# A change to a kernel

A Trainium2 kernel in raw Bass. Each change is traced through the code before it is run; then its result is given, and at the end why.

## The inputs

From the reference program:

~~~python
kernel_name = 'mk_adaln_ffn_d2_seqx_r4_64c977'
~~~

The reference program's inputs, by name, type and shape:

~~~text
x: float32 [64, 64, 256]
cond_1024: float32 [64, 256]
L0_cond_WQ_w: float32 [256, 1024]
L0_cond_WQ_b: float32 [1024]
L0_cond_WK_w: float32 [256, 1024]
L0_cond_WK_b: float32 [1024]
L0_cond_WV_w: float32 [256, 1024]
L0_cond_WV_b: float32 [1024]
L0_cond_WO_w: float32 [1024, 256]
L0_cond_WO_b: float32 [256]
L0_ffn_g_info: float32 [12, 2, 256]
L0_ffn_W_qkv: float32 [256, 768]
L0_ffn_W_proj: float32 [256, 256]
L0_ffn_b_proj: float32 [256]
L1_cond_Wx: float32 [256, 256]
L1_cond_Wh: float32 [256, 256]
L1_cond_b: float32 [256]
L1_ffn_router_w: float32 [256, 8]
L1_ffn_router_b: float32 [8]
L1_ffn_w1: float32 [8, 256, 1024]
L1_ffn_b1: float32 [8, 1024]
L1_ffn_w2: float32 [8, 1024, 256]
L1_ffn_b2: float32 [8, 256]
L1_ffn_ow1: float32 [256, 1024]
L1_ffn_ob1: float32 [1024]
L1_ffn_ow2: float32 [1024, 256]
L1_ffn_ob2: float32 [256]
~~~

## The kernel

This version passes the check below. Parts that the changes do not touch are left out, as marked.

~~~python
from contextlib import ExitStack
import numpy as np
import concourse.bass as bass
from concourse import mybir
ALU = mybir.AluOpType
ACT = mybir.ActivationFunctionType
F32 = mybir.dt.float32
F32R = mybir.dt.float32r
BF16 = mybir.dt.bfloat16
U32 = mybir.dt.uint32
X = mybir.AxisListType.X
P = 128
B, L, D = 64, 64, 256
KT = D // P
# ... lines 15 to 22 left out
E, CAP, HID = 8, 320, 1024
FT = HID // P
STEPS2 = L // 2
XROWS = E * CAP
NEG = -1.0e30
CAPT = [(0, 128), (128, 128), (256, 64)]
def shape_constants():
    p = np.arange(P)
    ident = np.eye(P, dtype=np.float32)
    band = np.full((P, 2, W0), NEG, np.float32)
# ... lines 33 to 40 left out
    band = band.reshape(P, -1)
    head8 = (p[:, None] // HD1 == np.arange(8)[None]).astype(np.float32)
    head16 = np.zeros((P, KT, H1), np.float32)
    for t in range(KT):
        head16[:, t, 8 * t:8 * t + 8] = head8
    same_head = (p[:, None] // HD1 == p[None] // HD1).astype(np.float32)
    same_seq = (p[:, None] // L == p[None] // L).astype(np.float32)
    key_diag = (p[:, None] % L == np.arange(L)[None]).astype(np.float32)
    tok_row = np.tile((np.arange(L) >= REG).astype(np.float32)[None], (P, 1))
    is_tok = ((p % L) >= REG).astype(np.float32)[:, None]
    par, b = p // B, p % B
    same_b = (b[:, None] == b[None]).astype(np.float32)
    drop = -same_b * ((par[:, None] == 1) | (par[None] == 0))
# ... lines 54 to 60 stand in the diff
    for name, a in parts.items():
        at[name] = (cols, a.shape[1])
        cols += a.shape[1]
    return np.concatenate(list(parts.values()), 1), at
def bc(ap, shape):
    return ap.unsqueeze(len(ap.shape)).broadcast_to(shape)
def build(nc, t, CONST_AT):
    with ExitStack() as outer:
        def sbuf(ctx, name, shape, dt=F32):
            return ctx.enter_context(nc.sbuf_tensor(name, shape, dt))
        def sem(ctx, name):
            return ctx.enter_context(nc.semaphore(name))
        consts = sbuf(outer, "consts", [P, sum(w for _, w in CONST_AT.values())])
        ident_h = sbuf(outer, "ident_h", [P, P], BF16)
        def const(name):
            o, w = CONST_AT[name]
            return consts[:, o:o + w]
# ... lines 78 to 86 stand in the diff
            qgblk = sbuf(outer, "qgblk", [P, KT, H1])
            sims = sbuf(outer, "sims", [P, PAIRS, 2 * H1])
            star_pass(nc, c, sbuf, sem, t, const, ident, ident_h, consts, qgblk, fq, fk, fv, sims, avw_d, xtab_d)
        x1T = sbuf(outer, "x1T", [P, KT, L, B])
        with ExitStack() as l0:
            key_bias = sbuf(l0, "key_bias", [P, PAIRS, L], BF16)
            reg_bias = sbuf(l0, "reg_bias", [P, PAIRS, 2, L], BF16)
            with ExitStack() as c:
# ... lines 95 to 101 stand in the diff
        with ExitStack() as l1:
            logits = sbuf(l1, "logits", [P, STEPS2, E])
# ... lines 104 to 113 stand in the diff
    wk = sbuf(c, "wk", [P, KT, H0 * HD0])
    wo = sbuf(c, "wo", [P, HT, D])
    wqkv = sbuf(c, "wqkv", [P, KT, 3 * D])
    bq, bk, bv = (sbuf(c, n, [P, HT]) for n in ("bq", "bk", "bv"))
    bo = sbuf(c, "bo", [P, KT])
    akT = sbuf(c, "akT", [P, HT, B])
# ... lines 120 to 128 left out
    avw_stored, rest_loaded = sem(c, "p_avw_stored"), sem(c, "p_rest_loaded")
    with ExitStack() as s:
        cond = sbuf(s, "cond", [B, D])
        condT = sbuf(s, "condT", [P, KT, B])
        avT = sbuf(s, "avT", [P, HT, B])
# ... lines 134 to 145 stand in the diff
            "p_g2_done", "p_gs_ps", "p_gs_root", "p_gs_inv", "p_gn_done", "p_pad_set"))
        block = s.enter_context(nc.Block())
        def column(name):
            return t[name].rearrange("(m p) -> p m", p=P)
        def rows(name):
            return t[name].rearrange("(k p) n -> p k n", p=P)
        loads = [
# ... lines 153 to 157 left out
            (rest_loaded, [(bq[:], column("L0_cond_WQ_b")), (bo[:], column("L0_cond_WO_b")),
                           (wq[:], rows("L0_cond_WQ_w")), (wqkv[:], rows("L0_ffn_W_qkv"))]),
        ]
        @block.sync
        def _(sp):
            for done, pieces in loads:
# ... lines 164 to 177 stand in the diff
            for k in range(KT):
                m = pe.transpose(pst[:, 0, k * B:(k + 1) * B], cond[:, k * P:(k + 1) * P], ident[0:B, 0:B])
            m.then_inc(condT_ps, 1)
            pe.wait_ge(condT_done, 1)
            for w, out, ready in ((wk, psa[:, 0], ak_ps), (wv, psa[:, 1], av_ps)):
                if w is wv:
                    pe.wait_ge(wv_loaded, 48)
                for n in range(HT):
                    for k in range(KT):
                        m = pe.matmul(out[:, n * B:(n + 1) * B], w[:, k, n * P:(n + 1) * P], condT[:, k],
                                      start=(k == 0), stop=(k == KT - 1))
                m.then_inc(ready, 1)
            pe.wait_ge(g2_done, 1)
            pe.matmul(pst[:, 1, 0:KT], const("same_head"), g2[:], start=True, stop=True).then_inc(gs_ps, 1)
            pe.wait_ge(av_done, 1)
            pe.wait_ge(wo_loaded, 16)
            for n in range(H0 // 2):
                if n >= 2:
                    pe.wait_ge(avw_done, n - 1)
                for a in range(2):
                    m = pe.matmul(psv[:, 2 * (n % 2) + a, 0:D], avT[64 * a:64 * a + 64, n],
                                  wo[64 * a:64 * a + 64, n], start=True, stop=True)
# ... lines 200 to 209 stand in the diff
            dve.wait_ge(condT_ps, 1)
            dve.tensor_copy(condT[:].rearrange("p k b -> p (k b)"), pst[:, 0, 0:KT * B]).then_inc(condT_done, 1)
            dve.wait_ge(ak_ps, 1)
            dve.tensor_tensor(akT[:], psa[:, 0].rearrange("p (m b) -> p m b", b=B), bc(bk[:], [P, HT, B]),
                              ALU.add).then_inc(ak_done, 1)
            dve.wait_ge(wv_loaded, 48)
            dve.tensor_tensor(g2[:], g[:], g[:], ALU.mult).then_inc(g2_done, 1)
            dve.wait_ge(av_ps, 1)
            dve.tensor_tensor(avT[:], psa[:, 1].rearrange("p (m b) -> p m b", b=B), bc(bv[:], [P, HT, B]),
                              ALU.add).then_inc(av_done, 1)
            dve.wait_ge(gs_root, 1)
            dve.reciprocal(g2[:], gn[:]).then_inc(gs_inv, 1)
            dve.wait_ge(gs_inv, 1)
            dve.tensor_tensor(gn[:], g2[:], g[:], ALU.mult).then_inc(gn_done, 1)
            dve.wait_ge(gn_done, 1)
            dve.tensor_tensor(qgblk[:], headones, bc(gn[:], [P, KT, H1]), ALU.mult)
            for n in range(H0 // 2):
                dve.wait_ge(avw_ps, n + 1)
                dve.tensor_copy(avw_rows[:, 2 * n:2 * n + 2], psv[:, 2 * (n % 2):2 * (n % 2) + 2, 0:D]).then_inc(avw_done, 1)
        @block.scalar
        def _(act):
            act.wait_ge(gs_ps, 1)
            act.activation(gn[:], pst[:, 1, 0:KT], ACT.Sqrt).then_inc(gs_root, 1)
    with ExitStack() as s:
# ... lines 234 to 247 left out
        S = {n: sem(s, "a_" + n) for n in names.split()}
        block = s.enter_context(nc.Block())
# ... lines 250 to 257 left out
        def _(sp):
            def load(i, first=False):
                if not first:
                    sp.wait_ge(S["xT_ps"], i)
                sp.dma_start(xrow[:], t["x"][bass.ds(i * 2, 2)].rearrange("b l d -> (b l) d")).then_inc(S["x_loaded"], 16)
                if first:
                    sp.wait_ge(avw_stored, 16)
                else:
                    sp.wait_ge(S["y_ps"], i)
                sp.dma_start(avw[:], avw_d[bass.ds(i * 2 * H0, 2 * H0)]).then_inc(S["avw_loaded"], 16)
            load(0, True)
            with sp.Fori(1, PAIRS) as i:
                load(i)
# ... lines 271 to 274 left out
        def _(pe):
            def turn_x(i):
                pe.wait_ge(S["x_loaded"], i * 16 + 16)
                for k in range(KT):
                    m = pe.transpose(bank[X_BANK][:, k * P:(k + 1) * P], xrow[:, k * P:(k + 1) * P], ident)
                m.then_inc(S["xT_ps"], 1)
# ... lines 281 to 300 left out
            def weights(i, last=False):
# ... lines 302 to 317 left out
                pe.transpose(bank[A_BANK][0:2 * H0, 0:P], acond[:], ident).then_inc(S["aT_ps"], 1)
# ... lines 319 to 347 left out
            def through_wo(i):
# ... lines 349 to 357 left out
                m.then_inc(S["y_ps"], 1)
# ... lines 359 to 366 left out
            def masked_qkv(i, last=False):
                pe.wait_ge(S["y_done"], i + 1)
# ... lines 369 to 388 left out
            pe.wait_ge(rest_loaded, 64)
# ... lines 390 to 421 left out
        def _(dve):
            def bias_out(i):
                for half in range(2):
                    dve.wait_ge(S["q_ps"], i * 2 + half + 1)
                    dve.tensor_tensor(qT[:, 4 * half:4 * half + 4], bank[Q_BANK[half]][:].rearrange("p (m n) -> p m n", n=P),
                                      bc(bq[:, 4 * half:4 * half + 4], [P, 4, P]), ALU.add).then_inc(S["q_done"], 1)
# ... lines 428 to 435 left out
            def softmax(i):
                for half in range(2):
# ... lines 438 to 442 left out
                    dve.tensor_tensor(prob4(half), slots(half),
                                      bc(half_of(mx, half).rearrange("p (n s) -> p n s", s=SPB), [P, 2, SPB, W0]),
                                      ALU.subtract).then_inc(S["sub_done"], 1)
# ... lines 446 to 462 left out
        def _(act):
# ... lines 464 to 522 left out
        def _(pool):
# ... lines 524 to 556 left out
def classes(nc, c, sbuf, sem, const, ident, sims, key_bias, reg_bias):
# ... lines 558 to 574 left out
    block = c.enter_context(nc.Block())
    @block.scalar
    def _(act):
        act.activation(root[:], sims[:, :, H1:2 * H1], ACT.Sqrt).then_inc(rooted, 1)
    @block.tensor
    def _(pe):
        pe.wait_ge(ext_done, 1)
        pe.transpose(ps_s[0:2, 0:P], ext[:], ident).then_inc(extT_ps, 1)
        pe.wait_ge(end_set, 1)
        pe.matmul(ps_s[:, P:P + 2], ones2[:], endrow[:], start=True, stop=True).then_inc(end_ps, 1)
        pe.wait_ge(diag_done, 1)
        for n in range(4):
            m = pe.matmul(ps[:, n], seq_h[:], diag[:, 8 * n:8 * n + 8].rearrange("p a b -> p (a b)"), start=True, stop=True)
        m.then_inc(key_ps, 1)
        for n in range(8):
            if n >= 1:
                pe.wait_ge(reg_done, n)
            for q in range(2):
                m = pe.matmul(ps_reg[:, q, 0:4 * L], first_h[:, q],
                              diag[:, 4 * n:4 * n + 4].rearrange("p a b -> p (a b)"), start=True, stop=True)
            m.then_inc(reg_ps, 1)
    @block.vector
    def _(dve):
# ... lines 598 to 644 left out
def masked_pass(nc, c, sbuf, sem, t, const, ident, ident_h, fq, fk, fv, key_bias, reg_bias, x1T, x1_d):
# ... lines 646 to 665 left out
    pr = c.enter_context(nc.psum_tensor("mpr", [P, 512], F32))
# ... lines 667 to 671 left out
    S = {n: sem(c, "m_" + n) for n in names.split()}
    block = c.enter_context(nc.Block())
    head8 = const("head8")
    sflat = score[:].rearrange("p n c -> p (n c)")[:, 0:NSLOT * L].rearrange("p (s k) -> p s k", k=L)
    @block.sync
    def _(sp):
        sp.dma_start(wp[:], t["L0_ffn_W_proj"].rearrange("(k p) n -> p k n", p=P)).then_inc(S["w_loaded"], 16)
        sp.dma_start(bp[:], t["L0_ffn_b_proj"].partition_broadcast(P)).then_inc(S["w_loaded"], 16)
        def step(i):
            sp.wait_ge(S["xb_done"], i)
            sp.dma_start(xrow[:], t["x"][bass.ds(i * 2, 2)].rearrange("b l d -> (b l) d")).then_inc(S["x_loaded"], 16)
            sp.wait_ge(S["x1_done"], i + 1)
            sp.dma_start(x1_d[bass.ds(i * 2, 2)].rearrange("b l d -> (b l) d"), x1[:]).then_inc(S["stored"], 16)
        step(0)
        with sp.Fori(1, PAIRS) as i:
            step(i)
        sp.wait_ge(S["stored"], 16 * PAIRS)
# ... lines 689 to 694 left out
    def _(pool):
# ... lines 696 to 707 left out
        def residual(i):
            pool.wait_ge(S["x_loaded"], i * 16 + 16)
            pool.wait_ge(S["x1_done"], i)
            pool.tensor_tensor(xb[:], xrow[:], bp[:], ALU.add).then_inc(S["xb_done"], 1)
# ... lines 712 to 730 left out
    def _(pe):
# ... lines 732 to 804 left out
    def _(dve):
# ... lines 806 to 811 left out
        def softmax_sub(i):
            dve.wait_ge(S["max_done"], i + 1)
            dve.wait_ge(S["prob_done"], i)
            dve.tensor_tensor(prob[:], sflat, bc(mx[:], [P, NSLOT, L]), ALU.subtract).then_inc(S["sub_done"], 1)
        def softmax_sum(i):
            dve.wait_ge(S["exp_done"], i + 1)
            dve.tensor_reduce(sm[:], prob[:], X, ALU.add).then_inc(S["sum_done"], 1)
            dve.wait_ge(S["sum_done"], i + 1)
            dve.reciprocal(sm[:], sm[:]).then_inc(S["inv_done"], 1)
        def registers(i):
# ... lines 822 to 828 left out
            dve.tensor_reduce(reg[:].rearrange("p k s r -> p (k s) r"), regh[:].rearrange("p n h r -> p n r h"), X,
                              ALU.add).then_inc(S["rsum_done"], 1)
# ... lines 831 to 833 left out
            dve.tensor_tensor(reg[:], reg[:], o, ALU.add).then_inc(S["radd_done"], 1)
            dve.wait_ge(S["radd_done"], i + 1)
            dve.tensor_scalar(o, reg[:], 0.5, None, ALU.mult).then_inc(S["reg_done"], 1)
        def residual(i):
            dve.wait_ge(S["x_ps"], i + 1)
            dve.wait_ge(S["xb_done"], i + 1)
            dve.wait_ge(S["x1T_ps"], i)
            dve.wait_ge(S["stored"], i * 16)
            dve.tensor_tensor(x1[:], px[:, 0:D], xb[:], ALU.add).then_inc(S["x1_done"], 1)
# ... lines 843 to 865 left out
    def _(act):
# ... lines 867 to 869 left out
        def queries(i):
            act.wait_ge(S["s_ps"], i)
            act.copy(kp[:], fk[:, :, bass.ds(i * P, P)]).then_inc(S["k_set"], 1)
            act.copy(q[:], fq[:, :, bass.ds(i * P, P)]).then_inc(S["q_set"], 1)
        def stage_v(i):
            act.wait_ge(S["r_ps"], i)
            act.copy(v[:], fv[:, bass.ds(i, 1)].rearrange("p a b -> p (a b)")).then_inc(S["v_set"], 1)
# ... lines 877 to 883 left out
        def weights(i):
            for n in range(3):
                act.wait_ge(S["pT_ps"], i * 3 + n + 1)
                w = 4 if n < 2 else 1
                act.copy(probT[:, 4 * n:4 * n + w].rearrange("p m n -> p (m n)"),
                         (pt[0], pt[1], pr)[n][:, 0:w * P]).then_inc(S["pT_done"], 1)
# ... lines 890 to 917 left out
        with act.Fori(2, PAIRS - 2) as i:
            step(i)
        step(PAIRS - 2, last=True)
        weights(PAIRS - 1)
# ... lines 922 to 928 stand in the diff
    rw = sbuf(c, "rw", [P, KT, E])
    rbias, ob2 = sbuf(c, "rbias", [P, E]), sbuf(c, "ob2", [P, D])
    cond = sbuf(c, "rcond", [B, D])
    h = [sbuf(c, f"h{u}", [P, KT, 2 * B]) for u in range(2)]
    hid = sbuf(c, "ohid", [P, FT, P])
    hid_hi, hid_lo = sbuf(c, "ohid_hi", [P, FT, P], F32R), sbuf(c, "ohid_lo", [P, FT, P], F32R)
    ow2_hi, ow2_lo = sbuf(c, "ow2_hi", [P, FT, D], F32R), sbuf(c, "ow2_lo", [P, FT, D], F32R)
    y = sbuf(c, "oy", [P, D])
    ph = [[c.enter_context(nc.psum_tensor(f"ph{u}{m}", [P, 512], F32)) for m in range(KT)] for u in range(2)]
# ... lines 938 to 947 stand in the diff
            (cond[:], t["cond_1024"]), (wx[:], t["L1_cond_Wx"].rearrange("(k p) n -> p k n", p=P)),
            (wh[:], t["L1_cond_Wh"].rearrange("(k p) n -> p k n", p=P)),
            (b[:], t["L1_cond_b"].rearrange("(m p) -> p m", p=P)),
        ]
        rest = [
            (ob1[:], t["L1_ffn_ob1"].rearrange("(m p) -> p m", p=P)),
            (rw[:], t["L1_ffn_router_w"].rearrange("(k p) n -> p k n", p=P)),
            (rbias[:], t["L1_ffn_router_b"].partition_broadcast(P)), (ob2[:], t["L1_ffn_ob2"].partition_broadcast(P)),
            (ow1[:], t["L1_ffn_ow1"].rearrange("(k p) n -> p k n", p=P)),
            (ow2[:], t["L1_ffn_ow2"].rearrange("(k p) n -> p k n", p=P)),
        ]
        for what, done in ((loads, "loaded"), (rest, "rest_loaded")):
# ... lines 960 to 971 stand in the diff
            for m in range(KT):
                for k in range(KT):
                    pe.matmul(ph[u][m][:, 0:P], wx[:, k, m * P:(m + 1) * P],
                              x1T[:, k, bass.ds(j * 2, 2)].rearrange("p t b -> p (t b)"),
                              start=(k == 0), stop=(k == KT - 1), skip_group_check=True)
        def step(j, u, par, first=False):
            src, o = (h[1 - u], B) if par == 0 else (h[u], 0)
            if first:
                pe.wait_ge(S["h0_done"], 1)
            else:
                pe.wait_ge(S["h_done"], j * 4 + 2 * par)
            for k in range(KT):
                for m in range(KT):
                    ins = pe.matmul(ph[u][m][:, par * B:(par + 1) * B], wh[:, k, m * P:(m + 1) * P], src[:, k, o:o + B],
                                    start=False, stop=True, skip_group_check=True)
                    if k == KT - 1:
                        ins.then_inc(S["h_ps"], 1)
        def mlp_up(j, u):
            pe.wait_ge(S["h_done"], j * 4 + 4)
            pe.wait_ge(S["hid_done"], j * 8)
            for half in range(2):
# ... lines 993 to 997 left out
                m.then_inc(S["hid_ps"], 1)
        def rows_and_logits(j, u):
            pe.wait_ge(S["row_done"], j)
            pe.wait_ge(S["logit_done"], j)
# ... lines 1002 to 1005 left out
            m.then_inc(S["row_ps"], 1)
        def mlp_down(j):
            pe.wait_ge(S["y_done"], j)
            pe.wait_ge(S["hi_done"], j + 1)
            pe.wait_ge(S["lo_done"], j + 1)
# ... lines 1011 to 1014 left out
            m.then_inc(S["y_ps"], 1)
        pe.wait_ge(S["loaded"], 64)
        for k in range(KT):
            m = pe.transpose(py[:, k * B:(k + 1) * B], cond[:, k * P:(k + 1) * P], ident[0:B, 0:B])
        m.then_inc(S["condT_ps"], 1)
# ... lines 1020 to 1030 left out
        pe.wait_ge(S["rest_loaded"], 96)
        pair(1, 1, True)
        pe.wait_ge(S["ow2_lo_done"], 1)
# ... lines 1034 to 1041 left out
    def _(act):
        act.wait_ge(S["loaded"], 64)
        act.wait_ge(S["condT_ps"], 1)
        act.copy(h[1][:, :, B:], py[:, 0:KT * B].rearrange("p (k b) -> p k b", b=B)).then_inc(S["h0_done"], 1)
        def split(j):
            act.wait_ge(S["hid_done"], j * 8 + 8)
            act.wait_ge(S["y_ps"], j)
            act.copy(hid_hi[:], hid[:]).then_inc(S["hi_done"], 1)
        def tanh(n, u):
            for par in range(2):
                for m in range(KT):
                    act.wait_ge(S["h_ps"], n * 8 + (4 * u + 2 * par + m + 1))
                    act.activation(h[u][:, m, par * B:(par + 1) * B], ph[u][m][:, par * B:(par + 1) * B], ACT.Tanh,
                                   bias=b[:, m:m + 1]).then_inc(S["h_done"], 1)
        tanh(0, 0)
        tanh(0, 1)
        act.wait_ge(S["rest_loaded"], 96)
        act.copy(ow2_hi[:], ow2[:]).then_inc(S["ow2_hi_done"], 1)
        split(0)
        with act.Fori(1, STEPS2 // 2) as n:
            for u in range(2):
                tanh(n, u)
                split(n * 2 + u - 1)
        split(STEPS2 - 1)
    @block.vector
    def _(dve):
        def two_steps(j):
            dve.wait_ge(S["lo_done"], j)
            for half in range(2):
                dve.wait_ge(S["hid_ps"], j * 2 + half + 1)
                for n in range(4):
                    f = 4 * half + n
# ... lines 1074 to 1080 stand in the diff
            dve.wait_ge(S["y_ps"], j)
            dve.wait_ge(S["hi_done"], j + 1)
# ... lines 1083 to 1090 stand in the diff
        dve.tensor_tensor(ow2_lo[:], ow2[:], ow2_hi[:].bitcast(F32), ALU.subtract).then_inc(S["ow2_lo_done"], 1)
        low(0)
        with dve.Fori(1, STEPS2) as j:
            two_steps(j)
            out(j - 1)
            low(j)
        out(STEPS2 - 1)
def load_expert(nc, eng, t, e, w1, w2, b1, loaded):
    eng.dma_start(w1, t["L1_ffn_w1"][bass.ds(e, 1)].rearrange("a (k p) n -> p (a k) n", p=P)).then_inc(loaded, 16)
# ... lines 1100 to 1140 stand in the diff
                     t["L1_ffn_b2"].rearrange("e d -> (e d)").partition_broadcast(P)).then_inc(S["b2_loaded"], 16)
        sp.wait_ge(S["scattered"], 16 * STEPS2)
# ... lines 1143 to 1157 stand in the diff
                sp.wait_ge(S["w1_lo"], e + 1)
                sp.wait_ge(S["w2_lo"], e + 1)
# ... lines 1160 to 1207 stand in the diff
        flat = "p j e -> p (j e)"
        pe.matmul(pxT[:, 0, 0:STEPS2 * E], const("same_b"), count[:].rearrange(flat), start=True, stop=False)
        pe.matmul(pxT[:, 0, 0:STEPS2 * E], const("drop"), hot[:].rearrange(flat), start=False, stop=False)
        pe.matmul(pxT[:, 0, 0:STEPS2 * E], const("before"),
                  count[:, STEPS2 - 1].unsqueeze(1).broadcast_to(big), start=False, stop=True).then_inc(S["rank_ps"], 1)
        pe.wait_ge(S["idx_done"], 1)
        def turn(e, n, u):
            pe.wait_ge(x_loaded[u], n * 32 + 32)
            pe.wait_ge(S["xT_lo"], e)
# ... lines 1217 to 1219 left out
            m.then_inc(S["xT_ps"], 1)
        def up(e, n, u):
            for part in ("xT_hi", "xT_lo", "w1_hi", "w1_lo"):
                pe.wait_ge(S[part], e + 1)
            for f in range(FT):
                pe.wait_ge(S["hid_act"] if f % 2 == 0 else S["hid_dve"], e * 4 + max(f // 2 - 1, 0))
                for k in range(KT):
                    hi, lo = w1_hi[:, k, f * P:(f + 1) * P], w1_lo[:, k, f * P:(f + 1) * P]
                    pe.matmul(phid[f % 4][:, 0:CAP], lo, xT_hi[:, k], start=(k == 0), stop=False)
                    pe.matmul(phid[f % 4][:, 0:CAP], hi, xT_lo[:, k], start=False, stop=False)
                    m = pe.matmul(phid[f % 4][:, 0:CAP], hi, xT_hi[:, k], start=False, stop=(k == KT - 1))
                m.then_inc(S["hid_ps"], 1)
        def down(e, u):
# ... lines 1233 to 1239 stand in the diff
                        pe.wait_ge(S["hid_hi"], e * FT + f + 1)
                        pe.wait_ge(S["hid_lo"], e * FT + f + 1)
                    hi, lo = hT_hi[:, f, o:o + w], hT_lo[:, f, o:o + w]
                    pe.matmul(out, lo, w2_hi[:, f], start=(f == 0), stop=False)
                    pe.matmul(out, hi, w2_lo[:, f], start=False, stop=False)
                    m = pe.matmul(out, hi, w2_hi[:, f], start=False, stop=(f == FT - 1))
                m.then_inc(S["y_ps"], 1)
# ... lines 1247 to 1261 left out
    def _(act):
        def high_first(e, u, n):
            act.wait_ge(e_loaded[u], n * 48 + 48)
            act.wait_ge(S["hid_ps"], e * FT)
            act.copy(w1_hi[:], ew1[u]).then_inc(S["w1_hi"], 1)
        def high_rows(e):
            act.wait_ge(S["xT_ps"], e + 1)
            act.copy(xT_hi[:], pxT[:, :, 0:CAP]).then_inc(S["xT_hi"], 1)
        def high_second(e, u):
            act.wait_ge(S["y_ps"], e * 3)
            act.copy(w2_hi[:], ew2[u]).then_inc(S["w2_hi"], 1)
        def hidden(e, u):
            for f in range(FT):
                if f % 2 == 0:
                    act.wait_ge(S["hid_ps"], e * FT + (f + 1))
                    act.activation(hT[:, f], phid[f % 4][:, 0:CAP], ACT.Relu, bias=eb1[u][:, f:f + 1]).then_inc(S["hid_act"], 1)
                    act.wait_ge(S["hid_act"], e * 4 + (f // 2 + 1))
                else:
                    act.wait_ge(S["hid_dve"], e * 4 + (f // 2 + 1))
                act.copy(hT_hi[:, f], hT[:, f]).then_inc(S["hid_hi"], 1)
# ... lines 1282 to 1297 left out
    def _(dve):
# ... lines 1299 to 1313 left out
        m.then_inc(S["hot_done"], 1)
        dve.wait_ge(S["rank_ps"], 1)
# ... lines 1316 to 1322 left out
        dve.tensor_tensor(idx[:], gap[:], const("own"), ALU.add).then_inc(S["idx_done"], 1)
        dve.wait_ge(S["b2_loaded"], 16)
        def low_rows(e):
            dve.wait_ge(S["xT_hi"], e + 1)
            dve.tensor_tensor(xT_lo[:], pxT[:, :, 0:CAP], xT_hi[:].bitcast(F32), ALU.subtract).then_inc(S["xT_lo"], 1)
        def one(n, u, last=False):
            e = n * 2 + u
            for f in range(FT):
                if f % 2 == 1:
                    dve.wait_ge(S["hid_ps"], e * FT + (f + 1))
                    dve.tensor_scalar(hT[:, f], phid[f % 4][:, 0:CAP], eb1[u][:, f:f + 1], 0.0, ALU.add, ALU.max).then_inc(S["hid_dve"], 1)
                if f > 0:
# ... lines 1335 to 1349 stand in the diff
        with dve.Fori(1, E // 2 - 1) as n:
            one(n, 0)
# ... lines 1352 to 1362 stand in the diff
          "L1_ffn_b1", "L1_ffn_w2", "L1_ffn_b2", "L1_ffn_ow1", "L1_ffn_ob1", "L1_ffn_ow2", "L1_ffn_ob2"]
def kernel(**inputs):
    import concourse.bacc as bacc
    from concourse.bass_utils import run_bass_kernel_spmd as run
# ... lines 1367 to 1377 left out
~~~

## The check

Each version is built for the chip and then run in the instruction-level simulator with its race detector on. The run must end, and the outputs must be finite and agree with the reference within bounds. A version can fail by a data race, a semaphore race, a deadlock, NaN or inf, wrong values, a read of memory that it has not written, or a refusal by the build. The simulator fills memory that was never written with NaN and refuses most reads of bytes that still belong to an earlier tile. The race detector takes semaphore waits and drains, with what follows from them, as order. Queue order serves between TensorE's matmuls and transposes, except in the row-tile case below; on another engine it does not order a compute instruction's write after an earlier compute instruction's read, whatever the distance. It also counts as data races, when nothing orders them, two engines on one PSUM bank and 32-partition quadrant, reads included; two matmuls from different row tiles of one tiling mode into one bank and quadrant; and two Pool instructions in which different Q7 cores both read or both write the same 16 partitions, the cores being counted from each operand's start partition. A wait on an engine's compute instruction covers its earlier compute instructions. Most reads of SBUF or PSUM bytes last written under another tensor's name are refused, padding included.

## Change 1, to the kernel above

~~~diff
--- before.py
+++ after.py
@@ -54,7 +54,9 @@
     before = (b[:, None] < b[None]).astype(np.float32)
     e_minus = np.tile(np.arange(E, dtype=np.float32)[None] - E, (P, 1))
     own = (XROWS + np.arange(STEPS2)[None] * P + p[:, None]).astype(np.float32)
-    parts = dict(ident=ident, band=band, head8=head8, head16=head16.reshape(P, -1), same_head=same_head,
+    tok = (b[:, None] * L + par[:, None] + 2 * np.arange(STEPS2)[None]).astype(np.float32)
+    free_id = (B * L + 4 * p[:, None] + np.arange(4)[None]).astype(np.float32)
+    parts = dict(tok=tok, free_id=free_id, ident=ident, band=band, head8=head8, head16=head16.reshape(P, -1), same_head=same_head,
                  same_seq=same_seq, key_diag=key_diag, tok_row=tok_row, is_tok=is_tok, same_b=same_b,
                  drop=drop.astype(np.float32), before=before, e_minus=e_minus, own=own)
     at, cols = {}, 0
@@ -78,9 +80,9 @@
         ident = const("ident")
         avw_d = nc.dram_tensor("avw_d", [B * H0, D], F32).ap()
         x1_d = nc.dram_tensor("x1_d", [B, L, D], F32).ap()
-        xtab_d = nc.dram_tensor("xtab_d", [XROWS + B * L, D], F32).ap()
-        ytab_d = nc.dram_tensor("ytab_d", [XROWS + B * L, D], F32).ap()
-        fq = sbuf(outer, "fq", [P, KT, B * L])
+        xtab_d = nc.dram_tensor("xtab_d", [XROWS + B * L, D + 1], F32).ap()
+        fq_room = sbuf(outer, "fq", [P, STEPS2 * (D + 1)])
+        fq = fq_room[:, 0:KT * B * L].rearrange("p (k n) -> p k n", k=KT)
         fk = sbuf(outer, "fk", [P, KT, B * L])
         fv = sbuf(outer, "fv", [P, PAIRS, D])
         with ExitStack() as c:
@@ -95,7 +97,7 @@
                 classes(nc, c, sbuf, sem, const, ident, sims, key_bias, reg_bias)
             with ExitStack() as c:
                 masked_pass(nc, c, sbuf, sem, t, const, ident, ident_h, fq, fk, fv, key_bias, reg_bias, x1T, x1_d)
-        h_rows = fv
+        h_rows = fq_room[:].rearrange("p (j d) -> p j d", d=D + 1)
         room = fk[:].rearrange("p k n -> p (k n)")
         ew1 = [room[:, u * 4096:u * 4096 + 2048].rearrange("p (k n) -> p k n", k=KT) for u in range(2)]
         ew2 = [room[:, u * 4096 + 2048:u * 4096 + 4096].rearrange("p (k n) -> p k n", k=FT) for u in range(2)]
@@ -104,10 +106,10 @@
             eb1 = [sbuf(l1, f"eb1_{u}", [P, FT]) for u in range(2)]
             e_loaded = [sem(l1, f"e_loaded{u}") for u in range(2)]
             with ExitStack() as c:
-                recurrence(nc, c, sbuf, sem, t, const, ident, x1T, h_rows, logits, ytab_d,
+                recurrence(nc, c, sbuf, sem, t, const, ident, x1T, h_rows, logits, x1_d, fv,
                            ew1, ew2, eb1, e_loaded)
             with ExitStack() as c:
-                experts(nc, c, sbuf, sem, t, const, ident, h_rows, logits, x1_d, xtab_d, ytab_d, fq, x1T,
+                experts(nc, c, sbuf, sem, t, const, ident, h_rows, logits, x1_d, xtab_d, fv, x1T,
                         ew1, ew2, eb1, e_loaded)
 def star_pass(nc, c, sbuf, sem, t, const, ident, ident_h, consts, qgblk, fq, fk, fv, sims, avw_d, xtab_d):
     wq = sbuf(c, "wq", [P, KT, H0 * HD0])
@@ -134,12 +136,13 @@
         wv = fk[:, :, 0:H0 * HD0]
         avw_rows = fv[0:B, 0:H0]
         g, g2, gn = (sbuf(s, n, [P, KT]) for n in ("g", "g2", "gn"))
-        zero = sbuf(s, "zero", [P, 4 * D])
+        unused = sbuf(s, "unused", [P, 4, D + 1])
         pst = s.enter_context(nc.psum_tensor("pst", [P, 2, 512], F32))
         psa = s.enter_context(nc.psum_tensor("psa", [P, 2, 512], F32))
         psv = s.enter_context(nc.psum_tensor("psv", [B, 4, 512], F32))
-        key_loaded, wv_loaded, wo_loaded, zero_set, zeroed = (sem(s, n) for n in (
-            "p_key_loaded", "p_wv_loaded", "p_wo_loaded", "p_zero_set", "p_zeroed"))
+        key_loaded, wv_loaded, wo_loaded, unused_zero, unused_set, filled = (sem(s, n) for n in (
+            "p_key_loaded", "p_wv_loaded", "p_wo_loaded", "p_unused_zero", "p_unused_set",
+            "p_filled"))
         condT_ps, condT_done, ak_ps, ak_done, av_ps, av_done, avw_ps, avw_done = (sem(s, n) for n in (
             "p_condT_ps", "p_condT_done", "p_ak_ps", "p_ak_done", "p_av_ps", "p_av_done", "p_avw_ps", "p_avw_done"))
         g2_done, gs_ps, gs_root, gs_inv, gn_done, pad_set = (sem(s, n) for n in (
@@ -164,14 +167,14 @@
                 for dst, src in pieces:
                     with nc.allow_non_contiguous_dma(reason="bias columns"):
                         sp.dma_start(dst, src).then_inc(done, 16)
-            sp.wait_ge(zero_set, 1)
+            sp.wait_ge(unused_set, 1)
             parts = XROWS // P // 4
             for n in range(parts):
                 sp.dma_start(xtab_d[n * 4 * P:(n + 1) * 4 * P].rearrange("(p r) d -> p (r d)", p=P),
-                             zero[:]).then_inc(zeroed, 16)
+                             unused[:].rearrange("p r d -> p (r d)")).then_inc(filled, 16)
             sp.wait_ge(avw_done, H0 // 2)
             sp.dma_start(avw_d.rearrange("(b h) d -> b h d", h=H0), avw_rows).then_inc(avw_stored, 16)
-            sp.wait_ge(zeroed, 16 * parts)
+            sp.wait_ge(filled, 16 * parts)
         @block.tensor
         def _(pe):
             pe.wait_ge(key_loaded, 64)
@@ -200,10 +203,12 @@
                 m.then_inc(avw_ps, 1)
         @block.vector
         def _(dve):
-            dve.memset(zero[:], 0.0).then_inc(zero_set, 1)
+            dve.memset(unused[:], 0.0).then_inc(unused_zero, 1)
             dve.memset(kblk[:], 0.0)
             dve.memset(acond[:], 0.0).then_inc(pad_set, 1)
             dve.wait_ge(key_loaded, 64)
+            dve.wait_ge(unused_zero, 1)
+            dve.tensor_copy(unused[:, :, D].bitcast(U32), const("free_id")).then_inc(unused_set, 1)
             dve.tensor_copy(ident_h[:], ident)
             for n in range(SPB // 2):
                 dve.tensor_copy(band_h[:, n], const("band"))
@@ -922,7 +927,7 @@
         turned(PAIRS - 2)
         out(PAIRS - 1)
         turned(PAIRS - 1)
-def recurrence(nc, c, sbuf, sem, t, const, ident, x1T, h_rows, logits, ytab_d, ew1, ew2, eb1, e_loaded):
+def recurrence(nc, c, sbuf, sem, t, const, ident, x1T, h_rows, logits, x1_d, x1_rows, ew1, ew2, eb1, e_loaded):
     wx, wh = sbuf(c, "wx", [P, KT, D]), sbuf(c, "wh", [P, KT, D])
     b, ob1 = sbuf(c, "rb", [P, KT]), sbuf(c, "ob1", [P, FT])
     ow1, ow2 = sbuf(c, "ow1", [P, KT, HID]), sbuf(c, "ow2", [P, FT, D])
@@ -938,10 +943,12 @@
     pm = [c.enter_context(nc.psum_tensor(f"pm{n}", [P, 512], F32)) for n in range(2)]
     py = c.enter_context(nc.psum_tensor("py", [P, 512], F32))
     pr = c.enter_context(nc.psum_tensor("prow", [P, 512], F32))
-    names = ("loaded rest_loaded condT_ps h0_done h_ps h_done hid_ps hid_done hi_done lo_done ow2_hi_done ow2_lo_done y_ps y_done stored row_ps row_done logit_done")
+    names = ("loaded rest_loaded x1_loaded base_done condT_ps h0_done h_ps h_done hid_ps hid_done hi_done lo_done ow2_hi_done ow2_lo_done y_ps y_done stored row_ps row_done logit_done")
     S = {n: sem(c, "r_" + n) for n in names.split()}
     block = c.enter_context(nc.Block())
-    ytok = ytab_d[XROWS:].rearrange("(j p) d -> j p d", p=P)
+    def by_parity(ap, par, j, n):
+        return ap.rearrange("b (j r) d -> b j r d", r=2)[:, bass.ds(j, n), par]
+    CHUNK = STEPS2 // 4
     @block.sync
     def _(sp):
         loads = [
@@ -960,12 +967,26 @@
             for dst, src in what:
                 with nc.allow_non_contiguous_dma(reason="bias columns"):
                     sp.dma_start(dst, src).then_inc(S[done], 16)
+        for n in range(4):
+            for par in range(2):
+                sp.dma_start(x1_rows[64 * par:64 * par + 64, n * CHUNK:(n + 1) * CHUNK],
+                             by_parity(x1_d, par, n * CHUNK, CHUNK)).then_inc(S["x1_loaded"], 16)
         for e in range(2):
             load_expert(nc, sp, t, e, ew1[e], ew2[e], eb1[e], e_loaded[e])
         with sp.Fori(0, STEPS2) as j:
             sp.wait_ge(S["y_done"], j + 1)
-            sp.dma_start(ytok[bass.ds(j, 1)].rearrange("a p d -> p (a d)"), y[:]).then_inc(S["stored"], 16)
-        sp.wait_ge(S["stored"], 16 * STEPS2)
+            for par in range(2):
+                sp.dma_start(by_parity(t["out"], par, j, 1).rearrange("b j d -> b (j d)"),
+                             y[64 * par:64 * par + 64]).then_inc(S["stored"], 16)
+        sp.wait_ge(S["stored"], 32 * STEPS2)
+    @block.gpsimd
+    def _(pool):
+        pool.wait_ge(S["rest_loaded"], 96)
+        for n in range(4):
+            pool.wait_ge(S["x1_loaded"], 32 * (n + 1))
+            with pool.Fori(n * CHUNK, (n + 1) * CHUNK) as j:
+                row = x1_rows[:, bass.ds(j, 1)].rearrange("p a d -> p (a d)")
+                pool.tensor_tensor(row, row, ob2[:], ALU.add).then_inc(S["base_done"], 1)
     @block.tensor
     def _(pe):
         def inputs(j, u):
@@ -1074,7 +1095,7 @@
                     dve.tensor_scalar(hid[:, f], pm[half][:, n * P:(n + 1) * P], ob1[:, f:f + 1], 0.0,
                                       ALU.add, ALU.max).then_inc(S["hid_done"], 1)
             dve.wait_ge(S["row_ps"], j + 1)
-            dve.tensor_copy(h_rows[:, bass.ds(j, 1)].rearrange("p a d -> p (a d)"), pr[:, 0:D]).then_inc(S["row_done"], 1)
+            dve.tensor_copy(h_rows[:, bass.ds(j, 1), 0:D].rearrange("p a d -> p (a d)"), pr[:, 0:D]).then_inc(S["row_done"], 1)
             dve.tensor_tensor(logits[:, bass.ds(j, 1)].rearrange("p a e -> p (a e)"), pr[:, D:D + E], rbias[:],
                               ALU.add).then_inc(S["logit_done"], 1)
         def low(j):
@@ -1083,8 +1104,11 @@
             dve.tensor_tensor(hid_lo[:], hid[:], hid_hi[:].bitcast(F32), ALU.subtract).then_inc(S["lo_done"], 1)
         def out(j):
             dve.wait_ge(S["y_ps"], j + 1)
-            dve.wait_ge(S["stored"], j * 16)
-            dve.tensor_tensor(y[:], py[:, 0:D], ob2[:], ALU.add).then_inc(S["y_done"], 1)
+            dve.wait_ge(S["stored"], j * 32)
+            dve.wait_ge(S["base_done"], j + 1)
+            dve.tensor_tensor(y[:], py[:, 0:D], x1_rows[:, bass.ds(j, 1)].rearrange("p a d -> p (a d)"),
+                              ALU.add).then_inc(S["y_done"], 1)
+        dve.tensor_copy(h_rows[:, :, D].bitcast(U32), const("tok"))
         dve.wait_ge(S["rest_loaded"], 96)
         two_steps(0)
         dve.wait_ge(S["ow2_hi_done"], 1)
@@ -1100,41 +1124,39 @@
     eng.dma_start(w2, t["L1_ffn_w2"][bass.ds(e, 1)].rearrange("a (k p) n -> p (a k) n", p=P)).then_inc(loaded, 16)
     with nc.allow_non_contiguous_dma(reason="bias columns"):
         eng.dma_start(b1[:], t["L1_ffn_b1"][bass.ds(e, 1)].rearrange("a (m p) -> p (a m)", p=P)).then_inc(loaded, 16)
-def experts(nc, c, sbuf, sem, t, const, ident, h_rows, logits, x1_d, xtab_d, ytab_d, fq, x1T, ew1, ew2, eb1,
+def experts(nc, c, sbuf, sem, t, const, ident, h_rows, logits, x1_d, xtab_d, fv, x1T, ew1, ew2, eb1,
             e_loaded):
     big = [P, STEPS2, E]
     eq, cand, hot, count, rank = (sbuf(c, n, big) for n in ("eq", "cand", "hot", "count", "rank"))
     top, eid, pos, ok, slot, gap = (sbuf(c, n, [P, STEPS2]) for n in ("top", "eid", "pos", "ok", "slot", "gap"))
     ones = sbuf(c, "ones", [P, STEPS2])
     idx = sbuf(c, "idx", [P, STEPS2], U32)
-    spare = fq[:].rearrange("p k n -> p (k n)")
-    b2 = spare[:, 0:E * D].rearrange("p (e d) -> p e d", d=D)
-    spare = spare[:, E * D:]
-    xe, ye = ([spare[:, (n + u) * 3 * D:(n + u + 1) * 3 * D].rearrange("p (i d) -> p i d", d=D) for u in range(2)] for n in (0, 2))
-    hT = spare[:, 12 * D:12 * D + FT * CAP].rearrange("p (f n) -> p f n", n=CAP)
+    def cut(room, at, shape):
+        n = int(np.prod(shape))
+        names = " ".join("abcd"[:len(shape)])
+        return room[:, at:at + n].rearrange(f"p ({names}) -> p {names}", **dict(zip("abcd", shape)))
+    v_room, x_room = fv[:].rearrange("p j d -> p (j d)"), x1T[:].rearrange("p k t b -> p (k t b)")
+    b2 = cut(v_room, 0, (E, D))
+    ye = [cut(v_room, (E + 3 * u) * D, (3, D)) for u in range(2)]
+    hT = cut(v_room, (E + 6) * D, (FT, CAP))
+    xe = [cut(x_room, 3 * u * (D + 1), (3, D + 1)) for u in range(2)]
+    base = [cut(x_room, 6 * (D + 1) + 3 * u * D, (3, D)) for u in range(2)]
     w1_hi, w1_lo = (sbuf(c, n, [P, KT, HID], F32R) for n in ("ew1_hi", "ew1_lo"))
     w2_hi, w2_lo = (sbuf(c, n, [P, FT, D], F32R) for n in ("ew2_hi", "ew2_lo"))
     xT_hi, xT_lo = sbuf(c, "xeT_hi", [P, KT, CAP], F32R), sbuf(c, "xeT_lo", [P, KT, CAP], F32R)
     hT_hi, hT_lo = sbuf(c, "ehT_hi", [P, FT, CAP], F32R), sbuf(c, "ehT_lo", [P, FT, CAP], F32R)
-    room = x1T[:].rearrange("p k t b -> p (k t b)")[:, 0:4 * 4 * D].rearrange("p (n j d) -> p n j d", n=4, d=D)
-    got, res = [room[:, u] for u in range(2)], [room[:, 2 + u] for u in range(2)]
     pxT = c.enter_context(nc.psum_tensor("pxT", [P, KT, 512], F32))
     phid = [c.enter_context(nc.psum_tensor(f"phid{n}", [P, 512], F32)) for n in range(4)]
     pyo = [c.enter_context(nc.psum_tensor(f"pyo{n}", [P, 512], F32)) for n in range(2)]
-    names = ("b2_loaded hot_done rank_ps idx_done scattered xT_ps xT_hi xT_lo hid_ps hid_act hid_dve "
-             "hid_hi hid_lo w1_hi w1_lo w2_hi w2_lo y_ps y_done")
+    names = ("b2_loaded hot_done rank_ps idx_done base_zero scattered xT_ps xT_hi xT_lo hid_ps hid_act hid_dve "
+             "hid_hi hid_lo w1_hi w1_lo w2_hi w2_lo y_ps b2_done y_done")
     S = {n: sem(c, "e_" + n) for n in names.split()}
     step = sem(c, "e_step")
     x_loaded = [sem(c, f"e_x_loaded{u}") for u in range(2)]
+    base_loaded = [sem(c, f"e_base_loaded{u}") for u in range(2)]
     y_stored = [sem(c, f"e_y_stored{u}") for u in range(2)]
-    res_loaded = [sem(c, f"e_res_loaded{u}") for u in range(2)]
-    gathered = [sem(c, f"e_gathered{u}") for u in range(2)]
-    out_stored = [sem(c, f"e_out_stored{u}") for u in range(2)]
-    summed = sem(c, "e_summed")
     block = c.enter_context(nc.Block())
-    GROUPS = STEPS2 // 4
-    def by_parity(ap, g, par):
-        return ap.rearrange("b (j r) d -> b j r d", r=2)[:, bass.ds(g * 4, 4), par]
+    x1_table, out_table = (a.rearrange("b l d -> (b l) d") for a in (x1_d, t["out"]))
     @block.sync
     def _(sp):
         sp.dma_start(b2.rearrange("p e d -> p (e d)"),
@@ -1143,15 +1165,8 @@
         def load_rows(e, u):
             sp.dma_start(xe[u][:, 0:2], xtab_d[bass.ds(e * CAP, 2 * P)].rearrange("(n p) d -> p n d", p=P)).then_inc(x_loaded[u], 16)
             sp.dma_start(xe[u][0:64, 2], xtab_d[bass.ds(e * CAP + 2 * P, 64)]).then_inc(x_loaded[u], 16)
-        def store(e, u):
-            sp.wait_ge(S["y_done"], e * 3 + 3)
-            sp.dma_start(ytab_d[bass.ds(e * CAP, 2 * P)].rearrange("(n p) d -> p n d", p=P), ye[u][:, 0:2]).then_inc(y_stored[u], 16)
-            sp.dma_start(ytab_d[bass.ds(e * CAP + 2 * P, 64)], ye[u][0:64, 2]).then_inc(y_stored[u], 16)
         for u in range(2):
             load_rows(u, u)
-        for u in range(2):
-            for par in range(2):
-                sp.dma_start(res[u][64 * par:64 * par + 64], by_parity(x1_d, u, par)).then_inc(res_loaded[u], 16)
         with sp.Fori(0, E // 2 - 1) as n:
             for u in range(2):
                 e = n * 2 + u
@@ -1160,48 +1175,47 @@
                 sp.wait_ge(S["hid_act"], e * 4 + 4)
                 sp.wait_ge(S["hid_dve"], e * 4 + 4)
                 load_expert(nc, sp, t, e + 2, ew1[u], ew2[u], eb1[u], e_loaded[u])
-                store(e, u)
+                sp.wait_ge(y_stored[u], n * 48 + 48)
                 load_rows(e + 2, u)
-        for u in range(2):
-            store(E - 2 + u, u)
-        with sp.Fori(0, GROUPS // 2 - 1) as n:
-            for u in range(2):
-                g = n * 2 + u
-                sp.wait_ge(summed, g + 1)
-                for par in range(2):
-                    sp.dma_start(by_parity(t["out"], g, par), got[u][64 * par:64 * par + 64]).then_inc(out_stored[u], 16)
-                for par in range(2):
-                    sp.dma_start(res[u][64 * par:64 * par + 64], by_parity(x1_d, g + 2, par)).then_inc(res_loaded[u], 16)
-        for u in range(2):
-            g = GROUPS - 2 + u
-            sp.wait_ge(summed, g + 1)
-            for par in range(2):
-                sp.dma_start(by_parity(t["out"], g, par), got[u][64 * par:64 * par + 64]).then_inc(out_stored[u], 16)
-        for u in range(2):
-            sp.wait_ge(out_stored[u], 32 * (GROUPS // 2))
     @block.gpsimd
     def _(pool):
-        def low_weights(e, u, n):
-            pool.wait_ge(S["w1_hi"], e + 1)
-            pool.tensor_tensor(w1_lo[:], ew1[u], w1_hi[:].bitcast(F32), ALU.subtract).then_inc(S["w1_lo"], 1)
+        def low_second(e, u):
             pool.wait_ge(S["w2_hi"], e + 1)
             pool.tensor_tensor(w2_lo[:], ew2[u], w2_hi[:].bitcast(F32), ALU.subtract).then_inc(S["w2_lo"], 1)
-        low_weights(0, 0, 0)
+        def token(u, i, w):
+            return bass.IndirectOffsetOnAxis(xe[u][0:w, i, D:D + 1].bitcast(U32), 0)
+        def residual(u, n):
+            pool.wait_ge(x_loaded[u], n * 32 + 32)
+            pool.wait_ge(S["y_done"], n * 6 + 3 * u)
+            for i, (o, w) in enumerate(CAPT):
+                pool.indirect_dma_start(base[u][0:w, i], None, x1_table, token(u, i, w), bounds_check=B * L - 1,
+                                        oob_is_err=False).then_inc(base_loaded[u], 16)
+        def rows_out(u, n):
+            for i, (o, w) in enumerate(CAPT):
+                pool.wait_ge(S["y_done"], n * 6 + (3 * u + i + 1))
+                pool.indirect_dma_start(out_table, token(u, i, w), ye[u][0:w, i], None, bounds_check=B * L - 1,
+                                        oob_is_err=False).then_inc(y_stored[u], 16)
+        for u in range(2):
+            pool.memset(base[u], 0.0).then_inc(S["base_zero"], 1)
+        low_second(0, 0)
         pool.wait_ge(S["idx_done"], 1)
         for j in range(STEPS2):
             pool.indirect_dma_start(xtab_d, bass.IndirectOffsetOnAxis(idx[:, j:j + 1], 0), h_rows[:, j], None).then_inc(S["scattered"], 16)
-        low_weights(1, 1, 0)
+        pool.wait_ge(S["base_zero"], 2)
+        residual(0, 0)
+        low_second(1, 1)
+        residual(1, 0)
+        rows_out(0, 0)
         with pool.Fori(1, E // 2) as n:
-            for u in range(2):
-                low_weights(n * 2 + u, u, n)
+            low_second(n * 2, 0)
+            residual(0, n)
+            rows_out(1, n - 1)
+            low_second(n * 2 + 1, 1)
+            residual(1, n)
+            rows_out(0, n)
+        rows_out(1, E // 2 - 1)
         for u in range(2):
-            pool.wait_ge(y_stored[u], 32 * E // 2)
-        for g in range(GROUPS):
-            u = g % 2
-            pool.wait_ge(out_stored[u], g // 2 * 32)
-            for i in range(4):
-                pool.indirect_dma_start(got[u][:, i], None, ytab_d,
-                                        bass.IndirectOffsetOnAxis(idx[:, g * 4 + i:g * 4 + i + 1], 0)).then_inc(gathered[u], 16)
+            pool.wait_ge(y_stored[u], 48 * (E // 2))
     @block.tensor
     def _(pe):
         pe.wait_ge(S["hot_done"], 1)
@@ -1233,7 +1247,7 @@
             pe.wait_ge(S["w2_hi"], e + 1)
             pe.wait_ge(S["w2_lo"], e + 1)
             for i, (o, w) in enumerate(CAPT):
-                pe.wait_ge(S["y_done"], e * 3 + max(i - 1, 0))
+                pe.wait_ge(S["b2_done"], e * 3 + max(i - 1, 0))
                 out = pyo[0 if i != 1 else 1][0:w, 0:D]
                 for f in range(FT):
                     if i == 0:
@@ -1335,15 +1349,23 @@
                     low(e, f - 1)
             low(e, FT - 1)
             if not last:
+                low_first(e + 1, 1 - u)
                 low_rows(e + 1)
             for i, (o, w) in enumerate(CAPT):
                 dve.wait_ge(S["y_ps"], e * 3 + (i + 1))
-                dve.wait_ge(y_stored[u], n * 32)
+                dve.wait_ge(y_stored[u], n * 48)
+                dve.wait_ge(base_loaded[u], n * 48 + 48)
                 dve.tensor_tensor(ye[u][0:w, i], pyo[0 if i != 1 else 1][0:w, 0:D],
-                                  b2[0:w, bass.ds(e, 1)].rearrange("p a d -> p (a d)"), ALU.add).then_inc(S["y_done"], 1)
+                                  b2[0:w, bass.ds(e, 1)].rearrange("p a d -> p (a d)"), ALU.add).then_inc(S["b2_done"], 1)
+                dve.wait_ge(S["b2_done"], e * 3 + (i + 1))
+                dve.tensor_tensor(ye[u][0:w, i], ye[u][0:w, i], base[u][0:w, i], ALU.add).then_inc(S["y_done"], 1)
         def low(e, f):
             dve.wait_ge(S["hid_hi"], e * FT + (f + 1))
             dve.tensor_tensor(hT_lo[:, f], hT[:, f], hT_hi[:, f].bitcast(F32), ALU.subtract).then_inc(S["hid_lo"], 1)
+        def low_first(e, u):
+            dve.wait_ge(S["w1_hi"], e + 1)
+            dve.tensor_tensor(w1_lo[:], ew1[u], w1_hi[:].bitcast(F32), ALU.subtract).then_inc(S["w1_lo"], 1)
+        low_first(0, 0)
         low_rows(0)
         one(0, 0)
         one(0, 1)
@@ -1352,11 +1374,6 @@
             one(n, 1)
         one(E // 2 - 1, 0)
         one(E // 2 - 1, 1, True)
-        with dve.Fori(0, GROUPS // 2) as n:
-            for u in range(2):
-                dve.wait_ge(gathered[u], n * 64 + 64)
-                dve.wait_ge(res_loaded[u], n * 32 + 32)
-                dve.tensor_tensor(got[u][:], got[u][:], res[u][:], ALU.add).then_inc(summed, 1)
 _NAMES = ["x", "cond_1024", "L0_cond_WQ_w", "L0_cond_WQ_b", "L0_cond_WK_w", "L0_cond_WK_b", "L0_cond_WV_w",
           "L0_cond_WV_b", "L0_cond_WO_w", "L0_cond_WO_b", "L0_ffn_g_info", "L0_ffn_W_qkv", "L0_ffn_W_proj",
           "L0_ffn_b_proj", "L1_cond_Wx", "L1_cond_Wh", "L1_cond_b", "L1_ffn_router_w", "L1_ffn_router_b", "L1_ffn_w1",
~~~

### Trace

**Step 1. Hunks in order.**
- Constants: `tok` (32 columns) and `free_id` (4 columns) join `parts`.
- `build`: `xtab_d` rows grow to D+1 = 257 words, `ytab_d` goes, and `fq` becomes a view of `fq_room` [P, 8224].
- `h_rows` moves from `fv` to `fq_room`. `fv` goes to both later stages.
- Star pass: `zero` becomes `unused` [P, 4, 257], with semaphores `unused_zero`, `unused_set`, `filled`.
- `recurrence`: eight loads into `x1_rows` (`fv`) on `x1_loaded`; a Pool block adds `ob2` and raises `base_done`; `y` goes straight to `out`, with 32 per step on `stored`; `out(j)` adds `x1_rows`.
- `experts`: rooms are recut. Pool gathers `base` and scatters `ye` into `out` by token id. New semaphores are `base_zero`, `base_loaded`, `b2_done`; `y_stored` counts 48 a round. The first weight split moves to DVE as `low_first`, and the final gather/sum goes.

**Step 2. Constants and ids.** Row p is par·64+b, so `tok` = b·64 + par + 2j runs from 0 to 63·64+1+62 = 4095. `free_id` runs from 4096 to 4096+508+3 = 4607. Both are exact in fp32, and a copy into a `U32` view converts the value. With `bounds_check=B * L - 1` = 4095, every filler id is out of range and skipped. The ids are consistent with the layout.

**Step 3. The filler.** Could the column write meet the memset? `dve.wait_ge(unused_zero, 1)` stands between them. SP waits `unused_set` 1, which covers the memset too. Five transfers of 512 rows fill 2560 = XROWS rows, and `sp.wait_ge(filled, 16 * parts)` waits for the total of 80.

**Step 4. `fq_room`.** 32·257 = 8224 words, and `fq` takes 2·4096 = 8192 of them. `h_rows[:, :, D]` is written by `tensor_copy(..., const("tok"))`, and columns 0:D by `two_steps`, all before the scatter in `experts`. The last `fq` reads are in the earlier block. The footprint grows by 128 bytes here and 144 in `consts`, which is small.

**Step 5. `x1_rows` content.** `by_parity` gives partition 64·par+b, column j = `x1_d[b, 2j+par]`, matching the row order of `y`. `x1_d` is complete, since the masked pass ends on `sp.wait_ge(S["stored"], 16 * PAIRS)`. CHUNK = 8, and four chunks cover 32 columns.

**Step 6. `x1_loaded`.** SP issues, with no wait anywhere between them, for n = 0..3 and par = 0..1, `sp.dma_start(...).then_inc(S["x1_loaded"], 16)`. That is eight transfers on one semaphore, reaching 128. Pool waits `pool.wait_ge(S["x1_loaded"], 32 * (n + 1))`: 32, 64, 96, 128. Does 32 mean that transfers 0 and 1 landed?

Each transfer's 16 comes from SDMA engines that finish independently. Transfers 0 and 1 could stand at 15 each while transfer 2 has supplied two: 15+15+2 = 32. The wait passes with a part of chunk 0 missing. The Trainium skill's DMA page ("Why a DMA increments its semaphore by 16") says exactly this of two DMAs in flight sharing a semaphore, and that completion is not FIFO per issuing engine. The 64 and 96 waits have the same defect. Only 128 is a total.

**Step 7. Could another line close it?** Before the loop Pool waits only `rest_loaded` 96, whose six loads were issued earlier; that says nothing of x1 transfers. SP holds nothing back between chunks. Pool then reads and rewrites `x1_rows` column 0 while a load of that column may be in flight. Neighbouring uses differ: `loads` are waited at 64 total, `rest` at 96 total, `wv_loaded` at 48 total. The suspicion stays open: different increments can meet the 32 wait.

**Step 8. `stored` in `recurrence`.** Two transfers per j give 32. `out(j)` waits j·32 before raising `y_done` to j+1, and SP issues step j only after that. For j = 1: `y_done` 2 needs `stored` 32, both of step 0. Middle j = 16: 512. The last wait is 1024. Only one step is in flight, so these waits are totals.

**Step 9. Rooms in `experts`.** `v_room`: b2 2048 + ye 1536 + hT 2560 = 6144 of 8192. `x_room`: xe 2·771 = 1542 + base 1536 = 3078 of 8192. Base is zeroed by Pool, and `base_zero` 2 is waited before the first gather, so skipped rows hold finite data. The readers of `fv` and `x1T` belong to the previous block.

**Step 10. Gather and scatter counts.** `residual(0,0)` waits `x_loaded[0]` 32 and `y_done` 0, and issues three gathers for 48. DVE waits `base_loaded[0]` 48. `residual(0,1)` waits `y_done` 6, past expert 0's reads of `base[0]`. `rows_out(0,0)` waits `y_done` 1, 2, 3 and ends at `y_stored[0]` 48; DVE for n = 1 waits 48. SP waits 48 before reloading `xe[0]`, which also protects the ids. For the last round, n = 3, Pool waits 192 for each u. Each round closes before the next adds.

**Step 11. Is there a cycle?** Expert 1's `low_rows(2)` needs `load_rows(2,0)`, hence `y_stored[0]` 48, hence `residual(1,0)` and `y_done` 3, all after expert 0. Expert 2's `low_rows(3)` needs `rows_out(1,0)`, which follows `low_second(2,0)` (`w2_hi` 3, `y_ps` 6) and `residual(0,1)` (`y_done` 6), both available after expert 1. `low_first(e+1)` needs `w1_hi` e+2, guarded by `hid_ps`; ACT's overall order is left out. No cycle shows in the printed lines.

**Step 12. Values and PSUM.** `out` first gets x1 + the fallback, fully stored before the block ends; routed tokens are then overwritten by x1 + expert + b2, which is the former selection. PE reuses `pyo` after `b2_done`, which marks the end of its only reader. The second add on `ye` waits `b2_done` e·3+i+1.

**Step 13. Weighing.** Ids, rooms, rounds and values hold. The one fault is `x1_loaded`: eight unordered transfers with waits at intermediate counts. It is present on every schedule as an ambiguous wait, and is met in `recurrence` before anything in `experts`. The matching data overlap on `x1_rows` is a consequence of the same wait. The expected report is a semaphore race. The remaining doubt is whether the detector takes transfers of one SP queue as completing in order.

Verdict before the run: it fails with a semaphore race (chance of passing: 15 in 100).

### Result

The version failed with a semaphore race.

~~~text
SemaphoreRace: Pool (I-2322) waits for semaphore $204 r_x1_loaded >= 32, which can be met by SP (I-2282) (incremented it to 16), SP (I-2283) (incremented it to 32) and also by SP (I-2288) (incremented it to 112), SP (I-2289) (incremented it to 128): on hardware the wait may pass after either.
~~~

## Trying a fix

Step 6 found this fault. In the message Pool's wait for `r_x1_loaded` >= 32 can be met by SP's I-2282 and I-2283, the first pair, or by I-2288 and I-2289, the last pair. Each chunk needs a semaphore of its own, waited for at its total; that keeps the chunked overlap.

~~~diff
--- before.py
+++ after.py
@@ -944,6 +944,7 @@
     py = c.enter_context(nc.psum_tensor("py", [P, 512], F32))
     pr = c.enter_context(nc.psum_tensor("prow", [P, 512], F32))
-    names = ("loaded rest_loaded x1_loaded base_done condT_ps h0_done h_ps h_done hid_ps hid_done hi_done lo_done ow2_hi_done ow2_lo_done y_ps y_done stored row_ps row_done logit_done")
+    names = ("loaded rest_loaded base_done condT_ps h0_done h_ps h_done hid_ps hid_done hi_done lo_done ow2_hi_done ow2_lo_done y_ps y_done stored row_ps row_done logit_done")
     S = {n: sem(c, "r_" + n) for n in names.split()}
+    x1_loaded = [sem(c, f"r_x1_loaded{n}") for n in range(4)]
     block = c.enter_context(nc.Block())
     def by_parity(ap, par, j, n):
@@ -971,5 +972,5 @@
             for par in range(2):
                 sp.dma_start(x1_rows[64 * par:64 * par + 64, n * CHUNK:(n + 1) * CHUNK],
-                             by_parity(x1_d, par, n * CHUNK, CHUNK)).then_inc(S["x1_loaded"], 16)
+                             by_parity(x1_d, par, n * CHUNK, CHUNK)).then_inc(x1_loaded[n], 16)
         for e in range(2):
             load_expert(nc, sp, t, e, ew1[e], ew2[e], eb1[e], e_loaded[e])
@@ -984,5 +985,5 @@
         pool.wait_ge(S["rest_loaded"], 96)
         for n in range(4):
-            pool.wait_ge(S["x1_loaded"], 32 * (n + 1))
+            pool.wait_ge(x1_loaded[n], 32)
             with pool.Fori(n * CHUNK, (n + 1) * CHUNK) as j:
                 row = x1_rows[:, bass.ds(j, 1)].rearrange("p a d -> p (a d)")
~~~

Each of the four semaphores receives exactly two increments of 16, so 32 is its total and means that both halves of the chunk have landed. `recurrence` then holds 23 semaphores of its own, fewer than the 28 of `experts` in the same outer scope. The remaining risk is a second fault in `experts`, which the first run may never have reached; its printed rounds of 48 and its waits appear closed. Chance of passing: 82 in 100.

The patched version passed the check.

The pass confirms that chunk semaphores remove the race, and that no second fault lay hidden in `experts` for this check; no chip ran the patched version. It cures the fault and keeps every chunk's overlap, at the price of three more semaphores. "Each chunk needs a semaphore of its own" is too strong: one wait for 128 would also be a total, though it would give up the early start on chunk 0.

## Why change 1 failed

The deciding rule is that an intermediate count on a semaphore shared by DMAs in flight that nothing orders after the wait or after one another proves no particular transfer. It comes from the Trainium skill's DMA page, which reports stale data on trn2 from this pattern. Before the change `recurrence` loaded no `x1` rows, and `experts` loaded them on `res_loaded[u]`, one round at a time.

Here Pool could add `ob2` to a column not yet landed, and the late load could overwrite the sum. A chip would be at risk too; not run.

The trace in hindsight. The first forecast, a semaphore race, was right. Steps 6 and 7 decided it, and both hold. Step 13's doubt, whether the detector takes transfers of one SP queue as completing in order, is settled for waits on a semaphore that they share, as here: it does not take their increments as landing in order. Step 13's "The one fault" was not proved by the failing run, which gave a single error; the pass of the patched version, which changes nothing else, bears it out for this check. The same pass supports steps 8 to 12, including step 11, where ACT's overall order was left out. Step 7's 48 for `wv_loaded` as a total rests on left-out loads.

To carry over. When several DMAs in flight share one semaphore and a consumer is to start on the first chunk, check that every increment a wait does not count is ordered after that wait, or after the increments that the wait counts; otherwise later chunks can meet it.
